# A change to a kernel

A Trainium2 kernel in raw Bass. Each change is traced through the code before it is run; then its result is given, and at the end why.

## The inputs

From the reference program:

~~~python
kernel_name = 'mk_macaron_d1_jaxref_r4_1d1b89'
~~~

The reference program's inputs, by name, type and shape:

~~~text
L0_attn_x: float32 [4, 1024, 256]
L0_attn_Wq: float32 [256, 256]
L0_attn_Wk: float32 [256, 256]
L0_attn_Wv: float32 [256, 256]
L0_attn_Wa: float32 [256, 512]
L0_attn_Wg: float32 [256, 256]
L0_attn_Wo: float32 [256, 256]
L0_attn_ln1_scale: float32 [256]
L0_attn_ln1_bias: float32 [256]
L0_attn_W1: float32 [256, 1024]
L0_attn_b1: float32 [1024]
L0_attn_W2: float32 [1024, 256]
L0_attn_b2: float32 [256]
L0_attn_ln2_scale: float32 [256]
L0_attn_ln2_bias: float32 [256]
L0_ffn_gate_w: float32 [256, 8]
L0_ffn_gate_b: float32 [8]
L0_ffn_w1: float32 [8, 256, 1024]
L0_ffn_b1: float32 [8, 1024]
L0_ffn_w2: float32 [8, 1024, 256]
L0_ffn_b2: float32 [8, 256]
~~~

## The kernel

This version passes the check below. Parts that the changes do not touch are left out, as marked.

~~~python
from contextlib import ExitStack
import concourse.bass as bass
from concourse import mybir
F32 = mybir.dt.float32
F32R = mybir.dt.float32r
BF16 = mybir.dt.bfloat16
I32 = mybir.dt.int32
ALU = mybir.AluOpType
ACT = mybir.ActivationFunctionType
AX = mybir.AxisListType.X
P = 128
BATCH, SEQ, D, F = 4, 1024, 256, 1024
N = BATCH * SEQ
NE, CAP = 8, 160
SLOTS = NE * CAP
KD, KF = D // P, F // P
NT = N // P
BT = 512
# ... lines 19 to 24 stand in the diff
GE = 4
NG = NE // GE
GT = GE * CAP // P
GS = GE * CAP
QT = 2
QW = QT * P
RE, IM, KK, VV, GG, QQ = range(6)
NPR = 6
WE = KD * F + KF * D
# ... lines 34 to 40 left out
STEPS = (
    (2, "load_z", 0), (-1, "wo", 0), (0, "read", 4), (-2, "down", 1), (-2, "gelu", 7), (-1, "load_quarter", 0),
# ... lines 43 to 71 left out
class Chain:
    def __init__(self, eng, sem):
        self.eng, self.sem, self.base, self.n = eng, sem, 0, 0
    def step(self, ins):
        ins.then_inc(self.sem, 1)
        self.n += 1
        return self.n
    def after(self, n=None):
        n = self.n if n is None else n
        self.eng.wait_ge(self.sem, self.base + n)
    def link(self, ins):
        self.step(ins)
        self.after()
# ... lines 85 to 89 left out
        self.turn = i + c // 2
# ... lines 91 to 104 left out
def norm_rows(nc, out, x, mean, rstd):
    return nc.vector.tensor_scalar(out, x, mean, rstd, ALU.subtract, ALU.mult)
def macaron_kernel(nc, x, wq, wk, wv, wa, wg, wo, ln1_s, ln1_b, w1, b1, w2, b2, ln2_s, ln2_b,
                   gate_w, gate_b, ew1, eb1, ew2, eb2, out):
    x_mid = nc.dram_tensor("x_mid", [N, D], F32, kind="Internal").ap()
    z_mid = nc.dram_tensor("z_mid", [N, D], F32, kind="Internal").ap()
    xf = x.rearrange("b s d -> (b s) d")
    outf = out.rearrange("b s d -> (b s) d")
    ctx = ExitStack()
    with ctx:
# ... lines 115 to 121 stand in the diff
            desc=sb("desc", [P, NE], F32),
            first_slot=sb("first_slot", [P, NE], F32),
            tile_no=sb("tile_no", [P, ST], F32),
            tok_t=sb("tok_t", [P, NT], F32),
            tok_p=sb("tok_p", [P, 1], F32),
            not_first=sb("not_first", [P, NE, NT], F32),
            gate_w=sb("gate_w_sb", [P, KD, NE], F32), gate_b=sb("gate_b_sb", [P, NE], F32),
            eb=sb("eb", [NE * KF, P], F32), eb2r=sb("eb2r", [NE * KD, P], F32),
            b1t=sb("b1t", [P, NE * KF], F32), b2t=sb("b2t", [P, NE * KD], F32),
            eps_in=sb("eps_in", [P, ST], F32), eps_ln=sb("eps_ln", [P, ST], F32),
# ... lines 132 to 137 stand in the diff
        w1_h, w1_l = sb("w1_h", [P, KD, F], F32R), sb("w1_l", [P, KD, F], F32R)
        w2_h, w2_l = sb("w2_h", [P, KF, D], F32R), sb("w2_l", [P, KF, D], F32R)
        ring0 = sb("ring0", [P, WE], F32)
        dense = dict(w_in_h=w_in_h, w_in_l=w_in_l, wo_f=wo_f, w1_h=w1_h, w1_l=w1_l,
# ... lines 142 to 153 stand in the diff
        sems = ctx.enter_context(Semaphores(nc))
        def sb(name, shape, dt):
            return ctx.enter_context(nc.sbuf_tensor(f"{name}_{turn}", shape, dt))
        def sem(name):
            return sems.new(f"{name}_{turn}")
        ring = [ring0] + [sb(f"ring{s}", [P, WE], F32) for s in range(1, GE)]
        xg = sb("xg", [P, ST, D], F32)
        xn = sb("xn", [P, 2, D], F32)
        xdt = sb("xdt", [P, KD, SLOTS], F32)
        hid = sb("hid", [P, 2, KF, CAP], F32)
        eot = sb("eot", [P, KD, GS], F32)
        xo = sb("xo", [P, GT, D], F32)
# ... lines 166 to 184 left out
        if first:
            xc = [sb(f"xc{k}", [P, JT, D], F32) for k in range(RB)]
            xs = [xg[:, k * JT:(k + 1) * JT, :] for k in range(2)]
            xso = hot[:].rearrange("p t n -> p (t n)").bitcast(F32)[:, 0:GT * D].rearrange("p (t d) -> p t d", d=D)
            sto, mvo = sb("sto", [P, ST, 6], F32), sb("mvo", [P, ST, 2], F32)
            rso = sb("rso", [P, ST], F32)
            xt = [hid[:, k].rearrange("p m n -> p (m n)")[:, 0:KD * BT].rearrange("p (k n) -> p k n", k=KD)
                  for k in range(2)]
        made = sem("made")
# ... lines 194 to 199 stand in the diff
        w_in = [sem(f"w_in{k}") for k in range(GE)]
        raw_in = [sem(f"raw_in{k}") for k in range(RB)]
        raw_hi = sem("raw_hi")
        raw_done = sem("raw_done")
# ... lines 204 to 247 left out
        def raw_pieces():
            hi, lo = dense["w_in_h"], dense["w_in_l"]
            wa, wk, wv, wg, wq, wo, w1, w2 = dense_src
            for half in range(2):
                c = slice(half * D, (half + 1) * D)
                yield wa[:, c].rearrange("(k p) n -> p k n", p=P), hi[:, :, c], lo[:, :, c]
            for at, w in ((KK, wk), (VV, wv), (GG, wg), (QQ, wq)):
                c = slice(at * D, (at + 1) * D)
                yield w.rearrange("(k p) n -> p k n", p=P), hi[:, :, c], lo[:, :, c]
            for part in range(2):
                c = slice(part * F // 2, (part + 1) * F // 2)
                yield w1[:, c].rearrange("(k p) n -> p k n", p=P), dense["w1_h"][:, :, c], dense["w1_l"][:, :, c]
            for part in range(2):
                c = slice(part * KF // 2, (part + 1) * KF // 2)
                yield (w2[part * F // 2:(part + 1) * F // 2, :].rearrange("(k p) n -> p k n", p=P),
                       dense["w2_h"][:, c, :], dense["w2_l"][:, c, :])
        pieces = list(raw_pieces()) if first else []
        def raw_view(n):
            shape = pieces[n][1].shape
            return xc[n % RB][:].rearrange("p a b -> p (a b)")[:, 0:shape[1] * shape[2]].rearrange(
                "p (k n) -> p k n", k=shape[1])
        @block.sync
        def _(sp):
            if first:
                sp.dma_start(cst["gate_w"][:], gate_w.rearrange("(k p) e -> p k e", p=P)).then_inc(gp_in, 16)
# ... lines 273 to 278 stand in the diff
                        sp.wait_ge(tp_ready, KD * (n - RB + 1))
# ... lines 280 to 285 stand in the diff
                    sp.wait_ge(down_ready, KD * (e - GE + 1))
                sp.dma_start(w1_of(s), ew1[e].rearrange("(k p) f -> p k f", p=P)).then_inc(w_in[s], 16)
                sp.dma_start(w2_of(s), ew2[e].rearrange("(m p) d -> p m d", p=P)).then_inc(w_in[s], 16)
                if first and e == GE - 1:
                    sp.wait_ge(tp_ready, NB * KD)
                    for k in range(RB):
                        sp.wait_ge(z_kept[k], 16 * (NB // RB))
                    wo = dense_src[5]
                    sp.dma_start(dense["wo_f"][:], wo.rearrange("(k p) n -> p k n", p=P)).then_inc(wo_in, 16)
                    for n, (piece, _, _) in enumerate(pieces):
                        if n >= RB:
                            sp.wait_ge(raw_done, n + 1 - RB)
                        sp.dma_start(raw_view(n), piece).then_inc(raw_in[n % RB], 16)
        @block.gpsimd
        def _(pool):
            own = Chain(pool, gps)
            if first:
                def put(t, pattern, base=0, rows=0):
                    own.step(nc.gpsimd.iota(t, pattern=pattern, base=base, channel_multiplier=rows,
                                            allow_small_or_imprecise_dtypes=True))
                own.step(nc.gpsimd.memset(cst["ident"][:], 0.0))
# ... lines 307 to 318 left out
                own.after()
                own.step(nc.gpsimd.affine_select(out=cst["ident"][:], in_=cst["ident"][:], compare_op=ALU.not_equal,
# ... lines 321 to 327 left out
                for n in range(NB):
                    js = slice(n % 2 * JT, (n % 2 + 1) * JT)
                    pool.wait_ge(x_in[n % RB], 16 * (n // RB) + 16)
                    if n >= 2:
                        pool.wait_ge(xs_kept[n % 2], 16 * (n // 2))
                    nc.gpsimd.tensor_tensor(xs[n % 2], xc[n % RB][:],
                                            cst["ln2b"][:].unsqueeze(1).to_broadcast([P, JT, D]),
                                            ALU.add).then_inc(xs_ready, 1)
# ... lines 336 to 361 left out
            if first:
                for k in range(RB):
                    pool.wait_ge(z_kept[k], 16 * (NB // RB))
            for a in range(ST):
                if first:
                    pool.wait_ge(ovar, a + 1)
                    own.link(nc.gpsimd.tensor_tensor(rso[:, a:a + 1], mvo[:, a, 1:2], cst["eps_in"][:, 0:1], ALU.add))
# ... lines 369 to 371 left out
                    scatter(a, dst, xso, scattered)
                    pool.wait_ge(xo_ready, a + 1)
                    scatter(a, z_rows, xo, z_scattered)
                else:
                    pool.wait_ge(xo_ready, a + 1)
                    scatter(a, dst, xo, scattered)
            for k in range(GT):
                pool.wait_ge(scattered[k], 16 * NG)
                if first:
                    pool.wait_ge(z_scattered[k], 16 * NG)
        @block.vector
        def _(v):
            own = Chain(v, dve)
# ... lines 385 to 391 stand in the diff
                def row_stats(n):
                    js = range(n % 2 * JT, (n % 2 + 1) * JT)
                    v.wait_ge(x_in[n % RB], 16 * (n // RB) + 16)
                    if n >= 2:
                        v.wait_ge(xn_ready, n - 1)
                    for t, j in enumerate(js):
                        own.step(V.bn_stats(st[:, j, :], xc[n % RB][:, t, :]))
                    own.after()
# ... lines 400 to 404 left out
                def row_norm(n):
# ... lines 406 to 408 left out
                    for t in range(JT):
                        j = n % 2 * JT + t
                        ins = norm_rows(nc, xc[n % RB][:, t, :], xc[n % RB][:, t, :], mv[:, j, 0:1], rs[:, j:j + 1])
                    ins.then_inc(xn_ready, 1)
                def row_logits(n):
# ... lines 414 to 416 left out
                    V.tensor_tensor(cst["logits"][:, n * JT:(n + 1) * JT, :], lg, gb, ALU.add).then_inc(lg_done, 1)
# ... lines 418 to 432 left out
            V.tensor_tensor(r8[0], lg, wide(top), ALU.subtract).then_inc(shifted, 1)
# ... lines 434 to 478 left out
            own.step(V.scalar_tensor_tensor(ids[0][:], ids[0][:], float(P), ids[2][:], ALU.subtract, ALU.add))
            V.tensor_copy(idx_g[:], ids[1][:]).then_inc(idx_ready, 1)
            own.link(V.tensor_tensor(gate[:], lst[:, 2, :], lst[:, 3, :], ALU.add))
            own.step(V.tensor_copy(idx_s[:], ids[0][:]))
            own.link(V.tensor_tensor(gate[:], gate[:], lst[:, 4, :], ALU.add))
            own.link(V.tensor_scalar(gate[:], gate[:], 0.5, None, ALU.mult))
            for n, tiles in enumerate(BATCHES):
# ... lines 486 to 488 left out
                own.after()
# ... lines 490 to 496 left out
                for a in tiles:
                    if a >= XB:
                        v.wait_ge(gtp_ready, a - XB + 1)
                    norm_rows(nc, xn[:, a % XB, :], xg[:, a, :], mv[:, a, 0:1],
# ... lines 501 to 508 stand in the diff
            for a in range(ST):
                k = a % GT
                v.wait_ge(otp_ready, a + 1)
                if a >= GT:
                    v.wait_ge((z_scattered if first else scattered)[k], 16)
                if not first:
                    V.scalar_tensor_tensor(xo[:, k, :], bank[6 + a % 2][:, 0:D], gate[:, a:a + 1], xg[:, a, :],
                                           ALU.mult, ALU.add).then_inc(xo_ready, 1)
                    continue
                V.scalar_tensor_tensor(xo[:, k, :], bank[6 + a % 2][:, 0:D], gate[:, a:a + 1], xg[:, a, :],
                                       ALU.mult, ALU.add).then_inc(xo_made, 1)
# ... lines 520 to 524 left out
                V.tensor_tensor(xso[:, k, :], xo[:, k, :], cst["ln2b"][:], ALU.add).then_inc(xso_ready, 1)
# ... lines 526 to 529 left out
        def _(act):
            S = nc.scalar
            if first:
                for n in range(NB):
                    rows = slice(n * BT, (n + 1) * BT)
                    act.wait_ge(xs_ready, n + 1)
                    act.dma_start(dst[rows, :].rearrange("(j p) d -> p j d", p=P), xs[n % 2]).then_inc(xs_kept[n % 2], 16)
                    act.wait_ge(xn_ready, n + 1)
                    act.dma_start(z_rows[rows, :].rearrange("(j p) d -> p j d", p=P),
                                  xc[n % RB][:]).then_inc(z_kept[n % RB], 16)
                    for d in range(KD):
                        act.wait_ge(tp_ready, KD * n + d + 1)
                        S.activation(xt[n % 2][:, d, :], bank[4 * (n % 2) + d][:], ACT.Copy).then_inc(xt_ready, 1)
            act.wait_ge(shifted, 1)
            S.activation(r8[2], r8[0], ACT.Exp).then_inc(exped, 1)
            def turn_in(a):
                act.wait_ge(gtp_ready, a + 1)
                S.activation(xdt[:, :, a * P:(a + 1) * P],
                             bank[6 + a % 2][:, 0:KD * P].rearrange("p (k n) -> p k n", k=KD),
                             ACT.Copy).then_inc(xdt_ready, 1)
            def up(e):
                for m in range(KF):
                    b = m % 4
                    act.wait_ge(up_ready[b], 2 * e + m // 4 + 1)
                    S.activation(hid[:, e % 2, m, :], bank[b][:, 0:CAP], ACT.Gelu_apprx_tanh,
                                 bias=cst["b1t"][:, e * KF + m:e * KF + m + 1]).then_inc(gelu_done[b], 1)
            def down(e):
                if e >= GE:
                    act.wait_ge(otp_ready, -(-(e - GE + 1) * CAP // P))
                for d in range(KD):
                    act.wait_ge(down_ready, e * KD + d + 1)
                    S.activation(eot[:, d, slots(e)], bank[4 + d][:, 0:CAP], ACT.Identity,
                                 bias=cst["b2t"][:, e * KD + d:e * KD + d + 1]).then_inc(eo_done, 1)
# ... lines 563 to 567 left out
        def _(pe):
            T = nc.tensor
            ident = cst["ident"]
            if first:
# ... lines 572 to 574 left out
                T.transpose(bank[4][:, NE * KF:NE * (KF + KD)], cst["eb2r"][:],
                            ident[0:NE * KD, 0:NE * KD]).then_inc(bt_ready, 1)
# ... lines 577 to 603 left out
            T.matmul(bank[3][:, NT * NE:2 * NT * NE], cst["ones"][:], m2, start=True, stop=True).then_inc(count_ready, 1)
# ... lines 605 to 617 left out
            def up(e):
# ... lines 619 to 623 left out
                for m in range(KF):
# ... lines 625 to 627 left out
                    for k in range(KD):
                        ins = T.matmul(bank[b][:, 0:CAP], w1_of(s)[:, k, m * P:(m + 1) * P],
                                       xdt[:, k, e * CAP:(e + 1) * CAP], start=k == 0, stop=k == KD - 1)
                    ins.then_inc(up_ready[b], 1)
            def down(e):
# ... lines 633 to 636 left out
                for d in range(KD):
                    for m in range(KF):
                        ins = T.matmul(bank[4 + d][:, 0:CAP], w2_of(e % GE)[:, m, d * P:(d + 1) * P],
                                       hid[:, e % 2, m, :], start=m == 0, stop=m == KF - 1)
                    ins.then_inc(down_ready, 1)
            def turn_out(a):
                pe.wait_ge(eo_done, KD * (-(-(a + 1) * P // CAP)))
                if a > 1:
                    pe.wait_ge(xo_made if first else xo_ready, a - 1)
                else:
                    pe.wait_ge(xdt_ready, ST)
                c = slice(a % GT * P, (a % GT + 1) * P)
                for d in range(KD):
                    ins = T.transpose(bank[6 + a % 2][:, d * P:(d + 1) * P], eot[:, d, c], ident[:])
                ins.then_inc(otp_ready, 1)
# ... lines 652 to 658 stand in the diff
            return ctx.enter_context(nc.sbuf_tensor(name, shape, dt))
        def sem(name):
# ... lines 661 to 667 stand in the diff
        kv = [sb(f"kv{k}", [P, KD, BT]) for k in range(2)]
        qg = [sb(f"qg{k}", [P, KD, BT]) for k in range(2)]
        ta, tb, tg, tc, td = (sb(f"t_{k}", [P, KD, BT]) for k in "abgcd")
        carry = sb("carry", [P, KD, 3])
# ... lines 672 to 678 stand in the diff
        ht_h, ht_l = sb("ht_h", [P, KF, QW], F32R), sb("ht_l", [P, KF, QW], F32R)
# ... lines 680 to 686 stand in the diff
        tiny, quarter, minus_one = sb("tiny", [P, 1]), sb("quarter", [P, 1]), sb("minus_one", [P, JT])
        spare, spare_v = sb("spare", [P, 3]), sb("spare_w", [P, 1])
        stq = [sb(f"stq{k}", [P, QT, 6]) for k in range(3)]
        shq = [sb(f"shq{k}", [P, QT]) for k in range(2)]
        mvq = [sb(f"mvq{k}", [P, QT, 2]) for k in range(3)]
        rsq = [sb(f"rsq{k}", [P, QT]) for k in range(3)]
# ... lines 693 to 698 stand in the diff
        xr_in = [sem(f"xr_in{k}") for k in range(2)]
        o_stored = sem("o_stored")
        zh_ready = sem("zh_ready")
        proj_ready = [sem(f"proj_ready{k}") for k in range(2)]
# ... lines 703 to 711 left out
        n_ready, nt_ready, yf_ready, yt_ready = sem("n_ready"), sem("nt_ready"), sem("yf_ready"), sem("yt_ready")
# ... lines 713 to 717 left out
        def wait(eng, s, value):
            if not isinstance(value, int) or value > 0:
                eng.wait_ge(s, value)
        def is_first(b):
            return isinstance(b.i, int) and b.c == 0
        def steps(b, n):
            for k, name, j in STEPS:
                if n is None or 0 <= n + k < NB:
                    yield name, b.plus(k), j
        def run(eng, do, own, per):
            def go(b, n):
                for name, at, j in steps(b, n):
                    if name in do:
                        do[name](at, j)
# ... lines 732 to 738 left out
        def _(sp):
            def load_z(b, j):
                rows = z_mid[b.n * BT:(b.n + 1) * BT, :].rearrange("(j p) d -> p j d", p=P)
                if b.n >= 3:
# ... lines 743 to 757 stand in the diff
                wait(sp, x_ready, 2 * b.n - 1 + q)
                sp.dma_start(xr[q][:], xrows).then_inc(xr_in[q], 16)
            run(sp, dict(load_z=load_z, load_quarter=load_quarter), Chain(sp, gps), 0)
            sp.dma_start(ring0[:, 0:KD * F].rearrange("p (k f) -> p k f", k=KD),
                         ew1[0].rearrange("(k p) f -> p k f", p=P)).then_inc(ring_in, 16)
            sp.dma_start(ring0[:, KD * F:WE].rearrange("p (m d) -> p m d", m=KF),
                         ew2[0].rearrange("(m p) d -> p m d", p=P)).then_inc(ring_in, 16)
            sp.wait_ge(ring_in, 32)
        @block.gpsimd
        def _(pool):
# ... lines 768 to 775 left out
            own.after()
            G.memset(rsq[0][:], 0.0).then_inc(par_ready, 1)
            def power(rs, mv, eps, n, done, shift=None):
                own.step(G.tensor_tensor(rs[:], mv[:, :, 1], cst[eps][:, 0:n], ALU.add))
# ... lines 780 to 803 left out
        def _(v):
# ... lines 805 to 807 left out
            def stats(src, st, mv, n, done):
                for t in range(n):
                    own.step(V.bn_stats(st[:, t, :], src(t)))
                own.after()
                V.memset(spare_v[:], 0.0)
                for t in range(n):
                    ins = V.bn_aggr(mv[:, t, :], st[:, t, :])
                    if t < n - 1:
                        own.step(ins)
# ... lines 817 to 823 stand in the diff
                                             ALU.subtract))
                for k in range(KD):
                    v.wait_ge(zh_ready, b.n * KD + (k + 1))
                    V.tensor_tensor(zt_l[:, k, :], proj[k][:], zt_h[:, k, :].bitcast(F32),
                                    ALU.subtract).then_inc(proj_read[k], 1)
            def fold(b, j):
# ... lines 830 to 832 left out
                at = 1 + 3 * h
                if i == 1:
                    v.wait_ge(proj_read[0], use + (at + 2))
                    v.wait_ge(proj_ready[1], use + (at + 2))
                    V.tensor_tensor(k, k, proj[1][:], ALU.mult).then_inc(proj_read[1], 1)
                if i == 2:
                    v.wait_ge(proj_read[0], use + (at + 3))
                    v.wait_ge(proj_ready[1], use + (at + 3))
                    V.tensor_tensor(g, g, proj[1][:], ALU.mult).then_inc(proj_read[1], 1)
            def bits(t):
                return t.bitcast(I32)
            def size(b, j):
                for h in range(KD):
                    v.wait_ge(squares, b.n * 2 + (h + 1))
                    V.tensor_tensor(ta[:, h, :], ta[:, h, :], tb[:, h, :], ALU.add).then_inc(m2_ready, 1)
# ... lines 848 to 850 left out
            def denominator(b, j):
                own.after()
                for h in range(KD):
                    v.wait_ge(rho, b.n * 2 + (h + 1))
                    V.tensor_tensor(tc[:, h, :], tc[:, h, :], ta[:, h, :], ALU.add).then_inc(den_done, 1)
            def tangent(b, h):
                v.wait_ge(inverted, b.n * 2 + (h + 1))
                own.step(V.tensor_tensor(td[:, h, :], tc[:, h, :], tb[:, h, :], ALU.mult))
                V.tensor_tensor(tb[:, h, :], im[:, h, :], tb[:, h, :], ALU.mult).then_inc(im_used, 1)
                v.wait_ge(im_used, b.n * 2 + (h + 1))
                V.scalar_tensor_tensor(tb[:, h, :], td[:, h, :], 2.0, tb[:, h, :], ALU.subtract,
                                       ALU.mult).then_inc(t_done, 1)
            def phase(b, j):
                for h in range(KD):
                    first = 0.0 if b.par == 0 else carry[:, h, 0:1]
                    v.wait_ge(angle, b.n * 2 + (h + 1))
                    V.tensor_tensor_scan(td[:, h, :], tb[:, h, :], tb[:, h, :], first, ALU.add,
                                         ALU.add).then_inc(phi, 1)
            def whole(b, j):
                for h in range(KD):
                    v.wait_ge(rounded, b.n * 2 + (h + 1))
                    V.scalar_tensor_tensor(tb[:, h, :], td[:, h, :], TURN, bits(tc[:, h, :]), ALU.mult,
                                           ALU.subtract).then_inc(frac, 1)
# ... lines 874 to 887 left out
            def scan(b, part):
                k = kv[b.par]
                out, src = (k, ta) if part == 0 else (ta, tb)
                own.after()
                for h in hs:
                    first = 0.0 if b.par == 0 else carry[:, h, 1 + part:2 + part]
                    own.step(V.tensor_tensor_scan(out[:, h, :], tg[:, h, :], src[:, h, :], first, ALU.mult, ALU.add))
            def rotate(b, j):
                k = kv[b.par]
                own.after()
                if b.par == 0:
                    own.step(V.tensor_copy(carry[:, :, 1:2], k[:, :, BT - 1:BT]))
                    own.step(V.tensor_copy(carry[:, :, 2:3], ta[:, :, BT - 1:BT]))
                    own.after()
                own.step(V.tensor_tensor(k[:], k[:], td[:], ALU.mult))
                own.step(V.tensor_tensor(ta[:], ta[:], tc[:], ALU.mult))
            def gated(b, part):
                k, g = kv[b.par], qg[b.par]
                if part == 0:
                    own.after()
                    V.tensor_tensor(k[:], k[:], ta[:], ALU.add).then_inc(rotated, 1)
                    v.wait_ge(rotated, b.n + 1)
                    wait(v, wo_ready, b.n * 2)
# ... lines 911 to 916 stand in the diff
                V.tensor_tensor(vn[:], o_attn[:].rearrange("p (t d) -> p t d", t=QT), zb[b.n % 3][:, q * QT:(q + 1) * QT, :],
                                ALU.add).then_inc(o_attn_read, 1)
                v.wait_ge(o_attn_read, quarter_no + 1)
                wait(v, rstd[0], quarter_no)
                stats(lambda t: vn[:, t, :], stq[0], mvq[0], QT, var[0])
            def mix_split(b, q):
# ... lines 923 to 929 stand in the diff
                pair = slice(2 * m, 2 * m + 2)
                V.tensor_tensor(ht_l[:, pair, :], hf[m % 2][:], ht_h[:, pair, :].bitcast(F32),
                                ALU.subtract).then_inc(h_split, 1)
            def out_stats(b, q):
                quarter_no = b.n * 2 + q
                o = o_ffn[:].rearrange("p (t d) -> p t d", t=QT)
                v.wait_ge(down_ready, quarter_no + 1)
                stats(lambda t: o[:, t, :], stq[1], mvq[1], QT, var[1])
                v.wait_ge(var[1], quarter_no + 1)
                wait(v, o_stored, quarter_no * 16)
                wait(v, x3_ready, quarter_no)
                for t in range(QT):
                    ins = V.scalar_tensor_tensor(xo[:, t, :], o[:, t, :], mvq[1][:, t, 0:1], ln2s_b[:],
                                                 ALU.subtract, ALU.mult)
# ... lines 944 to 946 left out
            def out_norm(b, q):
                quarter_no = b.n * 2 + q
                v.wait_ge(o_ffn_read, quarter_no + 1)
                v.wait_ge(rstd[1], quarter_no + 1)
# ... lines 951 to 957 left out
                v.wait_ge(x_ready, quarter_no + 1)
                wait(v, rstd[2], quarter_no)
                stats(lambda t: xo[:, t, :], stq[2], mvq[2], QT, var[2])
            def logits(b, q):
                v.wait_ge(lgq_ready, b.n * 2 + (q + 1))
                V.tensor_tensor(cst["logits"][:, bass.ds(b.n * JT + q * QT, QT), :],
                                turn_x[:, 0:QT * NE].rearrange("p (t e) -> p t e", e=NE),
                                cst["gate_b"][:].unsqueeze(1).to_broadcast([P, QT, NE]), ALU.add).then_inc(lgq_done, 1)
# ... lines 966 to 973 left out
        def _(act):
            S = nc.scalar
            own = Chain(act, actc)
            act.wait_ge(par_ready, 1)
            def norm_rows_act(out, x, rs, shift, n, done):
                for t in range(n):
                    ins = S.activation(out[:, t, :], x[:, t, :], ACT.Identity, scale=rs[:, t:t + 1],
                                       bias=shift[:, t:t + 1])
# ... lines 982 to 987 left out
            def next_norm(b, q):
                act.wait_ge(rstd[2], b.n * 2 + (q + 1))
                wait(act, x3t_ready, b.n * 2 + q)
                norm_rows_act(x3, xo, rsq[2], shq[1], QT, x3_ready)
            def z_turn(b, j):
                for k in range(KD):
                    act.wait_ge(proj_ready[k], b.n * 7 + 1)
                    S.activation(zt_h[:, k, :], proj[k][:], ACT.Copy).then_inc(zh_ready, 1)
            def read(b, j):
# ... lines 997 to 999 left out
                at = b.n * 7 + (1 + 3 * h + i + 1)
                act.wait_ge(proj_ready[0], at)
                if i == 0:
                    if later:
                        wait(act, gate_done, b.n)
                    S.activation(re[:, h, :], proj[0][:], ACT.Copy).then_inc(proj_read[0], 1)
                    act.wait_ge(proj_ready[1], at)
                    if later:
                        wait(act, im_used, b.n * 2 + (h - 1))
                    S.activation(im[:, h, :], proj[1][:], ACT.Copy).then_inc(proj_read[1], 1)
                if i == 1:
                    if b.c > 1 or not isinstance(b.i, int):
                        wait(act, yg_done, b.n * 2 + (h - 3))
                    S.activation(k, proj[0][:], ACT.Copy).then_inc(proj_read[0], 1)
                if i == 2:
                    S.activation(g, proj[0][:], ACT.Silu).then_inc(proj_read[0], 1)
            def square(b, j):
                act.wait_ge(proj_read[0], b.n * 7 + 5)
                act.wait_ge(proj_read[1], b.n * 7 + 5)
                wait(act, rotated, b.n)
                for h in range(KD):
                    own.step(S.activation(ta[:, h, :], re[:, h, :], ACT.Square))
                    S.activation(tb[:, h, :], im[:, h, :], ACT.Square).then_inc(squares, 1)
            def root(b, j):
                for h in range(KD):
                    act.wait_ge(m2_ready, b.n * 2 + (h + 1))
                    S.activation(ta[:, h, :], ta[:, h, :], ACT.Sqrt, bias=tiny[:, 0:1]).then_inc(rho, 1)
            def inverse(b, j):
# ... lines 1028 to 1030 left out
                for h in range(KD):
                    own.after(own.n - 1 + h)
                    S.activation(tb[:, h, :], tb[:, h, :], ACT.Abs_reciprocal_sqrt).then_inc(inverted, 1)
            def gate_half(b, j):
                act.wait_ge(rho, b.n * 2 + KD)
                S.activation(tg[:], ta[:], ACT.Sigmoid).then_inc(half_ready, 1)
            def phase(b, j):
                for h in range(KD):
                    act.wait_ge(t_done, b.n * 2 + (h + 1))
                    S.activation(tb[:, h, :], tb[:, h, :], ACT.Arctan, scale=-1.0).then_inc(angle, 1)
                own.step(S.activation(spare[:, 0:1], tiny[:], ACT.Silu))
            def rounding(b, j):
                for h in range(KD):
                    act.wait_ge(phi, b.n * 2 + (h + 1))
                    S.activation(tc[:, h, :].bitcast(I32), td[:, h, :], ACT.Copy, scale=TURN).then_inc(rounded, 1)
            def whole(b, j):
                act.wait_ge(frac, b.n * 2 + KD)
                own.step(S.activation(td[:], tb[:], ACT.Abs))
                own.step(S.activation(tc[:], tb[:], ACT.Sin, scale=TWO_PI))
                own.after(own.n - 1)
                S.activation(td[:], td[:], ACT.Sin, scale=-TWO_PI, bias=quarter[:, 0:1]).then_inc(trig, 1)
            def back(b, j):
# ... lines 1053 to 1072 stand in the diff
                    ins = S.activation(hf[m % 2][:, t, :], upb[m % 2][:, t * QW:(t + 1) * QW],
                                       ACT.Gelu_apprx_tanh, bias=b1_t[:, 2 * m + t:2 * m + t + 1])
                    own.step(ins)
                own.after()
                S.activation(ht_h[:, 2 * m:2 * m + 2, :], hf[m % 2][:], ACT.Copy).then_inc(gelu_done[m % 2], 1)
            def next_turn(b, q):
                quarter_no = b.n * 2 + q
                act.wait_ge(x3t_ready, quarter_no + 1)
                wait(act, lgq_ready, quarter_no)
                S.activation(x3t[:].rearrange("p k n -> p (k n)"), turn_x[:], ACT.Copy).then_inc(x3t_done, 1)
            run(act, dict(mix_norm=mix_norm, next_norm=next_norm, z_turn=z_turn, read=read, back=back, square=square, root=root, inverse=inverse, phase=phase, rounding=rounding, turns=whole,
                          gate_half=gate_half, mix_turn=mix_turn, gelu=gelu, next_turn=next_turn), own,
                2 * (13 + (JT - 1) + 2 * (3 + KF + 2 * (QT - 1))))
        @block.tensor
        def _(pe):
            T = nc.tensor
            pe.wait_ge(par_ready, 1)
            def split_matmul(out, left, right, start, stop):
                T.matmul(out, left[0], right[0], start=start, stop=False)
                T.matmul(out, left[0], right[1], start=False, stop=False)
                return T.matmul(out, left[1], right[0], start=False, stop=stop)
            def z_turn(b, j):
                pe.wait_ge(z_in[b.n % 3], b.n // 3 * 16 + 16)
                for k in range(KD):
                    wait(pe, proj_read[k], b.n * 7)
                    for t in range(JT):
                        ins = T.transpose(proj[k][:, t * P:(t + 1) * P], zb[b.n % 3][:, t, k * P:(k + 1) * P], ident[:])
                    ins.then_inc(proj_ready[k], 1)
            def project(b, j):
# ... lines 1102 to 1104 left out
                for n in range(2):
                    wait(pe, proj_read[n], b.n * 7 + (1 + 3 * h + i))
                    c = slice((2 * i + n) * D + h * P, (2 * i + n) * D + (h + 1) * P)
                    for k in range(KD):
# ... lines 1109 to 1116 stand in the diff
                    c = slice((q * QT + t) * P, (q * QT + t + 1) * P)
                    for k in range(KD):
                        ins = T.matmul(o_attn[:, t * D:(t + 1) * D], yo[:, k, c], wo_f[:, k, :], start=k == 0,
                                       stop=k == KD - 1)
                ins.then_inc(wo_ready, 1)
# ... lines 1122 to 1128 stand in the diff
                                          ident[:])
                ins.then_inc(nt_ready, 1)
            def up(b, j):
                q, m = divmod(j, KF // 2)
                if m == 0:
                    pe.wait_ge(yt_ready, b.n * 2 + (q + 1))
                wait(pe, gelu_done[m % 2], b.n * 4 + (2 * q + m // 2))
                for t in range(2):
                    c = slice((2 * m + t) * P, (2 * m + t + 1) * P)
                    for k in range(KD):
                        ins = split_matmul(upb[m % 2][:, t * QW:(t + 1) * QW], (w1_h[:, k, c], w1_l[:, k, c]),
                                           (yt_h[q][:, k, :], yt_l[:, k, :]), k == 0, k == KD - 1)
# ... lines 1141 to 1146 stand in the diff
                    o = o_ffn[:, t * D:(t + 1) * D]
                    for m in range(KF):
                        if t == 0 and m % 2 == 0:
                            pe.wait_ge(h_split, b.n * 8 + (4 * q + m // 2 + 1))
                        split_matmul(o, (ht_h
[:, m, c], ht_l[:, m, c]), (w2_h[:, m, :], w2_l[:, m, :]), m == 0, False)
# ... lines 1153 to 1160 stand in the diff
                pe.wait_ge(x3_ready, quarter_no + 1)
                wait(pe, lgq_done, quarter_no)
                for k in range(KD):
                    for t in range(QT):
                        ins = T.transpose(turn_x[:, k * QW + t * P:k * QW + (t + 1) * P], x3[:, t, k * P:(k + 1) * P],
                                          ident[:])
                ins.then_inc(x3t_ready, 1)
            def logits(b, q):
                pe.wait_ge(x3t_done, b.n * 2 + (q + 1))
                for t in range(QT):
                    for k in range(KD):
                        ins = T.matmul(turn_x[:, t * NE:(t + 1) * NE], x3t[:, k, t * P:(t + 1) * P],
                                       cst["gate_w"][:, k, :], start=k == 0, stop=k == KD - 1)
                ins.then_inc(lgq_ready, 1)
            run(pe, dict(z_turn=z_turn, project=project, wo=wo, mix_turn=mix_turn, up=up, down=down,
# ... lines 1176 to 1194 left out
~~~

## The check

Each version is built for the chip and then run in the instruction-level simulator with its race detector on. The run must end, and the outputs must be finite and agree with the reference within bounds. A version can fail by a data race, a semaphore race, a deadlock, NaN or inf, wrong values, a read of memory that it has not written, or a refusal by the build. The simulator fills memory that was never written with NaN and refuses most reads of bytes that still belong to an earlier tile.

## Change 1, to the kernel above

~~~diff
--- before.py
+++ after.py
@@ -19,6 +19,7 @@
 JT = BT // P
 NB = N // BT
 XB = 2
+W1_PIECES = (6, 7)
 RB = 4
 ST = SLOTS // P
 BATCHES = (range(0, 2), range(2, 5), range(5, ST))
@@ -115,7 +116,7 @@
         def sb(name, shape, dt, c=ctx):
             return c.enter_context(nc.sbuf_tensor(name, shape, dt))
         cst = dict(
-            ident=sb("ident", [P, P], F32), ident_r=sb("ident_r", [P, P], F32R),
+            ident=sb("ident", [P, P], F32),
             iota_p=sb("iota_p", [P, P], F32),
             before=sb("before", [P, P], F32),
             ones=sb("ones", [P, P], F32),
@@ -132,6 +133,7 @@
             minus_half=sb("minus_half", [P, ST], F32),
             logits=sb("logits", [P, NT, NE], F32),
             ln2b=sb("ln2b", [P, D], F32),
+            ln1s=sb("ln1s", [P, KD], F32), ln1b=sb("ln1b", [P, KD], F32), b1=sb("b1_t", [P, KF], F32),
         )
         w_in_h, w_in_l = sb("w_in_h", [P, KD, NPR * D], F32R), sb("w_in_l", [P, KD, NPR * D], F32R)
         wo_f = sb("wo_f", [P, KD, D], F32)
@@ -142,12 +144,12 @@
                      w2_h=w2_h, w2_l=w2_l)
         dense_src = (wa, wk, wv, wg, wq, wo, w1, w2)
         bank = [ctx.enter_context(nc.psum_tensor(f"bank{k}", [P, 512], F32)) for k in range(8)]
-        expert_half_step(nc, 0, xf, x_mid, z_mid, ln2_b, bank, cst, ring0, gate_w, gate_b, ew1, eb1, ew2, eb2, dense,
-                         dense_src)
-        attention(nc, x_mid, z_mid, outf, bank, cst, dense, ring0, ew1, ew2, b1, b2, ln1_s, ln1_b, ln2_s, ln2_b)
+        expert_half_step(nc, 0, xf, x_mid, z_mid, (ln2_b, ln1_s, ln1_b, b1), bank, cst, ring0, gate_w, gate_b, ew1, eb1,
+                         ew2, eb2, dense, dense_src)
+        attention(nc, x_mid, z_mid, outf, bank, cst, dense, ring0, ew1, ew2, w1, b2, ln1_b, ln2_s)
         expert_half_step(nc, 1, outf, outf, None, None, bank, cst, ring0, gate_w, gate_b, ew1, eb1, ew2, eb2, None,
                          None)
-def expert_half_step(nc, turn, src, dst, z_rows, shift_row, bank, cst, ring0, gate_w, gate_b, ew1, eb1, ew2, eb2,
+def expert_half_step(nc, turn, src, dst, z_rows, norms, bank, cst, ring0, gate_w, gate_b, ew1, eb1, ew2, eb2,
                      dense, dense_src):
     first = turn == 0
     with ExitStack() as ctx:
@@ -194,6 +196,7 @@
         gp_in = sem("gp_in")
         x_in = [sem(f"x_in{k}") for k in range(RB)]
         z_kept, xs_kept = [sem(f"z_kept{k}") for k in range(RB)], [sem(f"xs_kept{k}") for k in range(2)]
+        ln1_in = sem("ln1_in")
         xo_made, row_in, wo_in = sem("xo_made"), sem("row_in"), sem("wo_in")
         xs_ready, ovar, orstd, xso_ready = sem("xs_ready"), sem("ovar"), sem("orstd"), sem("xso_ready")
         z_scattered = [sem(f"z_scattered{k}") for k in range(GT)]
@@ -273,6 +276,7 @@
                 sp.dma_start(cst["gate_b"][:], gate_b.partition_broadcast(P)).then_inc(gp_in, 16)
                 sp.dma_start(cst["eb"][:], eb1.rearrange("e (m p) -> (e m) p", p=P)).then_inc(gp_in, 16)
                 sp.dma_start(cst["eb2r"][:], eb2.rearrange("e (m p) -> (e m) p", p=P)).then_inc(gp_in, 16)
+                shift_row, ln1_s, ln1_b, b1 = norms
                 sp.dma_start(cst["ln2b"][:], shift_row.partition_broadcast(P)).then_inc(row_in, 16)
                 for n in range(NB):
                     if n >= RB:
@@ -280,6 +284,10 @@
                         sp.wait_ge(z_kept[n % RB], 16 * (n // RB))
                     sp.dma_start(xc[n % RB][:], src[n * BT:(n + 1) * BT, :].rearrange("(j p) d -> p j d", p=P)).then_inc(
                         x_in[n % RB], 16)
+            if first:
+                for name, w in (("ln1s", ln1_s), ("ln1b", ln1_b), ("b1", b1)):
+                    sp.dma_start(cst[name][:], w.rearrange("(k p) -> p k", p=P),
+                                 allow_slow_non_contiguous=True).then_inc(ln1_in, 16)
             for e in range(0 if first else 1, NE):
                 s = e % GE
                 if e >= GE:
@@ -385,7 +393,6 @@
             V = nc.vector
             if first:
                 v.wait_ge(made, 1)
-                own.link(V.tensor_copy(cst["ident_r"][:], cst["ident"][:]))
                 v.wait_ge(bt_ready, 1)
                 own.step(V.tensor_copy(cst["b1t"][:], bank[4][:, 0:NE * KF]))
                 V.tensor_copy(cst["b2t"][:], bank[4][:, NE * KF:NE * (KF + KD)]).then_inc(bt_done, 1)
@@ -501,8 +508,21 @@
                               rs[:, a:a + 1]).then_inc(gxn_ready, 1)
             if first:
                 v.wait_ge(wo_in, 16)
+            if first:
+                v.wait_ge(ln1_in, 48)
             for n, (_, hi, lo) in enumerate(pieces):
                 v.wait_ge(raw_in[n % RB], 16 * (n // RB + 1))
+                if n in W1_PIECES:
+                    raw = raw_view(n)
+                    for k in range(KD):
+                        ins = V.tensor_scalar(hi[:, k, :], raw[:, k, :], cst["ln1s"][:, k:k + 1], None, ALU.mult)
+                    ins.then_inc(raw_hi, 1)
+                    v.wait_ge(raw_hi, n + 1)
+                    for k in range(KD):
+                        ins = V.scalar_tensor_tensor(lo[:, k, :], raw[:, k, :], cst["ln1s"][:, k:k + 1],
+                                                     hi[:, k, :].bitcast(F32), ALU.mult, ALU.subtract)
+                    ins.then_inc(raw_done, 1)
+                    continue
                 V.tensor_copy(hi, raw_view(n)).then_inc(raw_hi, 1)
                 v.wait_ge(raw_hi, n + 1)
                 V.tensor_tensor(lo, raw_view(n), hi.bitcast(F32), ALU.subtract).then_inc(raw_done, 1)
@@ -652,7 +672,7 @@
             do = dict(turn_in=turn_in, up=up, down=down, turn_out=turn_out)
             for name, n in expert_steps():
                 do[name](n)
-def attention(nc, x_mid, z_mid, outf, bank, cst, dense, ring0, ew1, ew2, b1, b2, ln1_s, ln1_b, ln2_s, ln2_b):
+def attention(nc, x_mid, z_mid, outf, bank, cst, dense, ring0, ew1, ew2, w1, b2, ln1_b, ln2_s):
     with ExitStack() as ctx:
         sems = ctx.enter_context(Semaphores(nc))
         def sb(name, shape, dt=F32):
@@ -661,7 +681,7 @@
             return sems.new(name)
         w_in_h, w_in_l, wo_f = (dense[k] for k in ("w_in_h", "w_in_l", "wo_f"))
         w1_h, w1_l, w2_h, w2_l = (dense[k] for k in ("w1_h", "w1_l", "w2_h", "w2_l"))
-        ident, ident_r = cst["ident"], cst["ident_r"]
+        ident = cst["ident"]
         zb = [sb(f"zb{k}", [P, JT, D]) for k in range(3)]
         zt_h, zt_l = sb("zt_h", [P, KD, BT], F32R), sb("zt_l", [P, KD, BT], F32R)
         re, im = sb("re", [P, KD, BT]), sb("im", [P, KD, BT])
@@ -672,7 +692,6 @@
         yo = sb("yo", [P, KD, BT])
         xr = [sb(f"xr{k}", [P, QT, D]) for k in range(2)]
         vn = sb("vn", [P, QT, D])
-        yf = sb("yf", [P, KD, QW])
         yt_h = [sb(f"yt_h{k}", [P, KD, QW], F32R) for k in range(2)]
         yt_l = sb("yt_l", [P, KD, QW], F32R)
         hf = [sb(f"hf{k}", [P, 2, QW]) for k in range(2)]
@@ -680,7 +699,10 @@
         xo = sb("xq", [P, QT, D])
         x3 = sb("x3", [P, QT, D])
         x3t = sb("x3t", [P, KD, QW])
-        ln1s_t, ln1b_t, b1_t = sb("ln1s_t", [P, KD]), sb("ln1b_t", [P, KD]), sb("b1_tt", [P, KF])
+        b1_t = cst["b1"]
+        scale_f, scale_h = sb("scale_f", [P, KD, P]), sb("scale_h", [P, KD, P], F32R)
+        scale_l = sb("scale_l", [P, KD, P], F32R)
+        ln1b_raw = sb("ln1b_raw", [64, D])
         ln2s_b = sb("ln2s_b", [P, D])
         b2_raw, b2_hl = sb("b2_raw", [64, D]), sb("b2_hl", [P, D], F32R)
         b2_up, ones_r = sb("b2_up", [64, D], F32R), sb("ones_r", [P, P], F32R)
@@ -693,6 +715,8 @@
         proj = bank[0:2]
         upb = bank[2:4]
         turn_n, turn_x, o_attn, o_ffn = bank[4:8]
+        w1_in, b1_ready, b1_done = sem("w1_in"), sem("b1_ready"), sem("b1_done")
+        w1_raw = ring0[:, 0:KD * F].rearrange("p (k f) -> p k f", k=KD)
         par_in, par_ready, ring_in = sem("par_in"), sem("par_ready"), sem("ring_in")
         dve, actc, gps = sem("dve_own"), sem("act_own"), sem("gps_own")
         z_in = [sem(f"z_in{k}") for k in range(3)]
@@ -743,15 +767,12 @@
                     sp.wait_ge(o_attn_read, 2 * (b.n - 2))
                 sp.dma_start(zb[b.n % 3][:], rows).then_inc(z_in[b.n % 3], 16)
                 if is_first(b):
-                    sp.dma_start(ln1s_t[:], ln1_s.rearrange("(k p) -> p k", p=P),
-                                 allow_slow_non_contiguous=True).then_inc(par_in, 16)
-                    sp.dma_start(ln1b_t[:], ln1_b.rearrange("(k p) -> p k", p=P),
-                                 allow_slow_non_contiguous=True).then_inc(par_in, 16)
-                    sp.dma_start(b1_t[:], b1.rearrange("(k p) -> p k", p=P),
-                                 allow_slow_non_contiguous=True).then_inc(par_in, 16)
                     sp.dma_start(ln2s_b[:], ln2_s.partition_broadcast(P)).then_inc(par_in, 16)
                     sp.dma_start(b2_raw[0:1, :], b2.partition_broadcast(1)).then_inc(par_in, 16)
                     sp.dma_start(b2_raw[32:33, :], b2.partition_broadcast(1)).then_inc(par_in, 16)
+                    sp.dma_start(ln1b_raw[0:1, :], ln1_b.partition_broadcast(1)).then_inc(par_in, 16)
+                    sp.dma_start(ln1b_raw[32:33, :], ln1_b.partition_broadcast(1)).then_inc(par_in, 16)
+                    sp.dma_start(w1_raw, w1.rearrange("(k p) f -> p k f", p=P)).then_inc(w1_in, 16)
             def load_quarter(b, q):
                 r = bass.ds(b.n * BT + q * QW, QW)
                 xrows = x_mid[r, :].rearrange("(j p) d -> p j d", p=P)
@@ -817,7 +838,14 @@
                 ins.then_inc(done, 1)
             def z_low(b, j):
                 if is_first(b):
-                    v.wait_ge(par_in, 16 * 6)
+                    v.wait_ge(par_in, 16 * 5)
+                    own.step(V.tensor_tensor(b2_raw[0:1, :], b2_raw[0:1, :], ln1b_raw[0:1, :], ALU.add))
+                    own.link(V.tensor_tensor(b2_raw[32:33, :], b2_raw[32:33, :], ln1b_raw[32:33, :], ALU.add))
+                    for k in range(KD):
+                        own.step(V.tensor_scalar(scale_f[:, k, :], ident[:], cst["ln1s"][:, k:k + 1], None, ALU.mult))
+                    own.after()
+                    own.link(V.tensor_copy(scale_h[:], scale_f[:]))
+                    own.step(V.tensor_tensor(scale_l[:], scale_f[:], scale_h[:].bitcast(F32), ALU.subtract))
                     own.step(V.tensor_copy(b2_hl[0:1, :], b2_raw[0:1, :]))
                     own.link(V.tensor_copy(b2_up[32:33, :], b2_raw[32:33, :]))
                     own.link(V.tensor_tensor(b2_hl[32:33, :], b2_raw[32:33, :], b2_up[32:33, :].bitcast(F32),
@@ -911,6 +939,9 @@
                     V.tensor_tensor(yo[:], k[:], g[:], ALU.mult).then_inc(yg_done, 2)
             def mix_stats(b, q):
                 quarter_no = b.n * 2 + q
+                if is_first(b) and q == 0:
+                    v.wait_ge(b1_ready, 1)
+                    V.tensor_tensor(b1_t[:], b1_t[:], o_ffn[:, 0:KF], ALU.add).then_inc(b1_done, 1)
                 v.wait_ge(wo_ready, quarter_no + 1)
                 v.wait_ge(z_in[b.n % 3], b.n // 3 * 16 + 16)
                 wait(v, nt_ready, quarter_no)
@@ -923,7 +954,8 @@
                 quarter_no = b.n * 2 + q
                 v.wait_ge(yf_ready, quarter_no + 1)
                 wait(v, down_ready, quarter_no)
-                V.tensor_tensor(yt_l[:], yf[:], yt_h[q][:].bitcast(F32), ALU.subtract).then_inc(yt_ready, 1)
+                V.tensor_tensor(yt_l[:], turn_n[:].rearrange("p (k n) -> p k n", k=KD), yt_h[q][:].bitcast(F32),
+                                ALU.subtract).then_inc(yt_ready, 1)
             def split(b, j):
                 q, m = divmod(j, KF // 2)
                 v.wait_ge(gelu_done[m % 2], b.n * 4 + (2 * q + m // 2 + 1))
@@ -1053,20 +1085,13 @@
                 own.step(S.activation(spare[:, 1:2], tiny[:], ACT.Gelu_apprx_tanh))
             def mix_turn(b, q):
                 quarter_no = b.n * 2 + q
-                if is_first(b):
-                    act.wait_ge(par_in, 16 * 6)
                 act.wait_ge(nt_ready, quarter_no + 1)
-                wait(act, yt_ready, quarter_no)
                 wait(act, down_ready, quarter_no - 1)
-                for out in (yf, yt_h[q]):
-                    for k in range(KD):
-                        ins = S.activation(out[:, k, :], turn_n[:, k * QW:(k + 1) * QW], ACT.Identity,
-                                           scale=ln1s_t[:, k:k + 1], bias=ln1b_t[:, k:k + 1])
-                        if out is yf or k < KD - 1:
-                            own.step(ins)
-                ins.then_inc(yf_ready, 1)
+                S.activation(yt_h[q][:].rearrange("p k n -> p (k n)"), turn_n[:], ACT.Copy).then_inc(yf_ready, 1)
             def gelu(b, j):
                 q, m = divmod(j, KF // 2)
+                if is_first(b) and j == 0:
+                    act.wait_ge(b1_done, 1)
                 act.wait_ge(up_ready[m % 2], b.n * 4 + (2 * q + m // 2 + 1))
                 wait(act, h_split, b.n * 8 + (4 * q + (m - 1 if m > 1 else 0)))
                 for t in range(2):
@@ -1109,8 +1134,17 @@
                         ins = split_matmul(proj[n][:], (w_in_h[:, k, c], w_in_l[:, k, c]),
                                            (zt_h[:, k, :], zt_l[:, k, :]), k == 0, k == KD - 1)
                     ins.then_inc(proj_ready[n], 1)
+            def hidden_bias():
+                pe.wait_ge(w1_in, 16)
+                for m in range(KF):
+                    for k in range(KD):
+                        ins = T.matmul(o_ffn[:, m:m + 1], w1_raw[:, k, m * P:(m + 1) * P], cst["ln1b"][:, k:k + 1],
+                                       start=k == 0, stop=k == KD - 1)
+                ins.then_inc(b1_ready, 1)
             def wo(b, q):
                 quarter_no = b.n * 2 + q
+                if is_first(b) and q == 0:
+                    hidden_bias()
                 pe.wait_ge(yg_done, b.n * 2 + 2)
                 wait(pe, o_attn_read, quarter_no)
                 for t in range(QT):
@@ -1122,7 +1156,7 @@
             def mix_turn(b, q):
                 quarter_no = b.n * 2 + q
                 pe.wait_ge(n_ready, quarter_no + 1)
-                wait(pe, yf_ready, quarter_no)
+                wait(pe, yt_ready, quarter_no)
                 for k in range(KD):
                     for t in range(QT):
                         ins = T.transpose(turn_n[:, k * QW + t * P:k * QW + (t + 1) * P], vn[:, t, k * P:(k + 1) * P],
@@ -1141,6 +1175,8 @@
                 ins.then_inc(up_ready[m % 2], 1)
             def down(b, q):
                 quarter_no = b.n * 2 + q
+                if is_first(b) and q == 0:
+                    pe.wait_ge(b1_done, 1)
                 wait(pe, o_ffn_read, quarter_no)
                 for t in range(QT):
                     c = slice(t * P, (t + 1) * P)
@@ -1153,8 +1189,9 @@
                     T.matmul(o, ones_r[:], b2_hl[:], start=False, stop=False)
                     for k in range(KD):
                         part = o[:, k * P:(k + 1) * P]
-                        T.matmul(part, yt_h[q][:, k, c], ident_r[:], start=False, stop=False)
-                        ins = T.matmul(part, yt_l[:, k, c], ident_r[:], start=False, stop=k == KD - 1)
+                        T.matmul(part, yt_h[q][:, k, c], scale_h[:, k, :], start=False, stop=False)
+                        T.matmul(part, yt_h[q][:, k, c], scale_l[:, k, :], start=False, stop=False)
+                        ins = T.matmul(part, yt_l[:, k, c], scale_h[:, k, :], start=False, stop=k == KD - 1)
                 ins.then_inc(down_ready, 1)
             def next_turn(b, q):
                 quarter_no = b.n * 2 + q
~~~

### Trace

1. Hunks in order.
- `W1_PIECES = (6, 7)` is added.
- `ident_r` is dropped. `cst` gains `ln1s`, `ln1b` [128,2] and `b1` [128,8].
- Call signatures change; new semaphore `ln1_in`; three SP loads increment it.
- The DVE copy into `ident_r` goes.
- The piece loop scales pieces 6 and 7 by `ln1s` (`raw_hi`, `raw_done`).
- Attention: `yf`, `ln1s_t`, `ln1b_t` go; `scale_f/h/l`, `ln1b_raw`, `w1_raw` (a view of `ring0`), `w1_in`, `b1_ready`, `b1_done` are added.
- `load_z`: five `par_in` DMAs plus the `w1_raw` load.
- `z_low`: b2 += ln1b, and the diagonal scale is built.
- `mix_stats`: `b1_t` += `o_ffn[:, 0:8]` (bank 7).
- `mix_split` reads `turn_n` (bank 4) instead of `yf`.
- ACT `mix_turn` becomes one Copy; `gelu` waits on `b1_done`.
- PE: `hidden_bias`; `mix_turn` waits on `yt_ready`; `down` waits on `b1_done` and uses `scale_h/l`.

2. Algebra. With n the normalised row, y = n·s + b. Then y@w1 + b1 = n@(s·w1) + (b@w1 + b1), and the residual is n@diag(s) + b. Pieces 0-1 are `wa`, 2-5 are wk, wv, wg, wq, 6-7 are `w1`, 8-9 are `w2`, so `W1_PIECES` names the right pieces. `"(k p) -> p k"` places element k·128+p at [p,k], matching `"(k p) n -> p k n"` for `w1`. In `down`, the output column j of `part` receives yt[j]·scale[j,j], and scale[j,j] = s[k·128+j]. The bias b enters through `b2_raw`. `hidden_bias` puts Σ w1[k·128+p, m·128+j]·b[k·128+p] on partition j, column m, the layout of `b1`. The rounding of `lo` is fp32-level. Values agree.

3. Piece loop counts. n=6: two `tensor_scalar`, the last increments `raw_hi` to 7, and `v.wait_ge(raw_hi, 7)` follows. The VectorE queue is strict FIFO per the Trainium skill's "PSUM — Partial Sum Buffer" page, so the increment on the last covers k=0. `raw_done` reaches 7 once. n=7 gives 8, n=9 gives 10; SP's `raw_done >= n+1-RB` is unchanged. `ln1_in` gets 3×16 = 48 and only the full 48 is awaited before `ln1s` is read.

4. `ln1b` and `b1` are first read in attention, by PE and DVE. DVE waited on `ln1_in` 48 in the first phase; the block boundary lines are left out. `w1_raw` overwrites `ring0`, which phase 0 read in its own block; that boundary is likewise left out.

5. `ring0` inside attention. Question: is the final reload `ew1[0]` into `ring0[:, 0:KD*F]` ordered after the `w1_raw` write and the `hidden_bias` reads? SP's last `load_quarter` (n=7, q=1) waits `x_ready >= 14`. `x_ready` comes from DVE `out_norm`, after `out_stats` waited `down_ready`, which a PE matmul later than `hidden_bias` increments. Matmuls complete in program order, and PE waited `w1_in` 16 first. The chain closes.

6. `par_in`: `ln2s_b`, two `b2_raw`, two `ln1b_raw` = 80 = `16 * 5`. The removed `act.wait_ge(par_in, 96)` guarded ACT's `ln1s_t`, `ln1b_t`, `b1_t`; ACT now reads only `b1_t`, behind `b1_done`.

7. `z_low` neighbours. The adds start both inputs at partition 0, then both at 32: same quadrant, rows written by the DMAs. `own.link` waits for both before `b2_raw` is copied. `scale_f` is followed by `own.after()`, `scale_h` by `link`, `scale_l` by the later links. PE reads `scale_*` in `down` behind `h_split` and `yt_ready`, later DVE increments. Six extra `own` steps occur only under `is_first`. Any handling of `base` and `per` in `run` would be in its left-out lines; ACT's `per` stays `2 * (13 + (JT - 1) + 2 * (3 + KF + 2 * (QT - 1)))`, which step 10 takes up.

8. Bank 7. `hidden_bias` runs eight groups in sequence, each with `start` on k=0; a later start clears bits only, and finished columns keep their data. DVE reads after `b1_ready` 1. PE's first `down` waits `b1_done` 1 before overwriting. `wo` meanwhile writes bank 6. Wait order: PE `wo(0,0)` needs only `w1_in`, issued at the first `load_z`; DVE `mix_stats` already waited on `wo_ready` there. No cycle.

9. Bank 4. ACT copies after `nt_ready >= q+1` and increments `yf_ready`; DVE reads after `yf_ready >= q+1`; PE overwrites for quarter q after `yt_ready >= q`. Quarter 1: PE waits for DVE's read of quarter 0; ACT waits for PE. The three engines are serialised. The dropped `wait(act, yt_ready, quarter_no)` now follows through `nt_ready`. `yt_h[q]` reuse keeps `down_ready >= quarter_no - 1`. DVE has one PSUM input. A new PE-on-DVE wait could cycle if `mix_split(q-1)` stood after something needing `nt_ready(q)`; ACT formerly waited on the same `yt_ready` at the same step name, and the `STEPS` order is mostly left out.

10. ACT's own count per block, old code. `square`: 2 steps. `inverse`: `own.after(own.n - 1 + h)` implies 2 steps in the left-out lines. `phase`: 1. `whole`: 2. `back`: 1 shown. That is 8 printed or implied. `gelu`: 2 per call × 8 calls = 16 = 2·KF. Old `mix_turn`: both `yf` writes and the k=0 `yt_h` write = 3 per quarter. `norm_rows_act` twice per quarter with n=QT matches `2 * (QT - 1)`. So the quarter term `3 + KF + 2 * (QT - 1)` decomposes exactly: 3 is `mix_turn`, the outer 2 is quarters per block, the leading 2 is blocks per trip. The new `mix_turn` makes no `own.step`, yet no hunk alters the constant. The real count falls by 3×2×2 = 12 per trip: constant 2·(16+26) = 84 against 72, if 13+3 matched before.

11. Does the constant matter? `Chain.after` waits `self.base + n`; `is_first` tests `isinstance(b.i, int)`, `steps` accepts `n is None`, and `bass.ds` appears, so a runtime loop exists and `per` is the argument that can advance `base` per trip. The rest of `run` (732-738) is left out. The term 13 exceeds the 8 counted in step 10, so the constant does not reduce to the printed steps: 13 + 3 = 16 against 8, a gap of 8, and `(JT - 1)` suggests a four-row norm that no printed ACT step performs. A constant that already overshoots in passing code would be unused. With NB = 8 and `if b.n >= 3:` in `load_z`, `b.n` is a Python integer there, which points to fully unrolled steps. `zb[b.n % 3]` indexes a Python list on PE, DVE and SP, and `z_in[b.n % 3]` likewise, which needs an integer `b.n`. This corrects the inference of a live loop: the steps are unrolled and `per` looks vestigial.

12. Space: `yf` frees 2 KiB, `ident_r` 0.5 KiB; the scales add 3 KiB and `ln1b_raw` 1 KiB. The total cannot be formed; growth is about 1.5 KiB. Legality: float32r outputs from DVE `tensor_scalar` and a one-column fp32 matmul; the Trainium skill does not say that either is refused.

13. Weighing. The stale `per` would deadlock only in a runtime loop, which the list indexing argues against. The riskiest new access is the DVE read of `turn_n`, closed by `v.wait_ge(yf_ready, quarter_no + 1)` and `wait(pe, yt_ready, quarter_no)`. Residual risks are space and the unseen step order. The forecast is a pass.

Verdict before the run: it passes the check (chance of passing: 66 in 100).

### Result

The version passed the check.

## Why change 1 passed

A near version failed with a data race:

~~~text
PsumBankConflict: PSUM bank conflict (core 0): Activation READ(bank5) and the earlier PE WRITE(bank5) both use PSUM bank 5, partitions 0-31, and nothing orders them: the earlier instruction is PE instruction #308 and engine Activation is only synchronized with PE instructions through #298.
Prior Instruction I-1501 :  PE Matmult out=[dt.float32@bank5_set+260:[[512, 128], [1, 1]]] in=[dt.float32@ln1b_set+1:[[2, 128], [1, 1]], dt.float32@xc3_0_set+512:[[1024, 128], [1, 128]]] start_tensor_calc=False stop_tensor_calc=True tile_size=(128, 128) tile_position=(0, 0) 
[cut]
~~~

From that version to this one (the hunks that bear on the fault; 6 others are left out):

~~~diff
--- before.py
+++ after.py
@@ -529,8 +527,4 @@
                 v.wait_ge(raw_hi, n + 1)
                 V.tensor_tensor(lo, raw_view(n), hi.bitcast(F32), ALU.subtract).then_inc(raw_done, 1)
-            if first:
-                v.wait_ge(b1_ready, 2)
-                V.tensor_tensor(cst["b1"][:], cst["b1"][:], bank[5][:, 256:256 + KF], ALU.add).then_inc(b1_done, 1)
-                v.wait_ge(b1_done, 1)
             for a in range(ST):
                 k = a % GT
@@ -676,21 +670,8 @@
                     ins = T.transpose(bank[6 + a % 2][:, d * P:(d + 1) * P], eot[:, d, c], ident[:])
                 ins.then_inc(otp_ready, 1)
-            def hidden_bias():
-                pe.wait_ge(ln1_in, 48)
-                for i, n in enumerate(W1_PIECES):
-                    pe.wait_ge(raw_in[n % RB], 16 * (n // RB + 1))
-                    raw = raw_view(n)
-                    for m in range(KF // 2):
-                        at = 256 + i * KF // 2 + m
-                        for k in range(KD):
-                            ins = T.matmul(bank[5][:, at:at + 1], raw[:, k, m * P:(m + 1) * P],
-                                           cst["ln1b"][:, k:k + 1], start=k == 0, stop=k == KD - 1)
-                    ins.then_inc(b1_ready, 1)
             do = dict(turn_in=turn_in, up=up, down=down, turn_out=turn_out)
             for name, n in expert_steps():
                 do[name](n)
-                if first and (name, n) == ("down", 2):
-                    hidden_bias()
-def attention(nc, x_mid, z_mid, outf, bank, cst, dense, ring0, ew1, ew2, b1, b2, ln1_s, ln1_b, ln2_s, ln2_b):
+def attention(nc, x_mid, z_mid, outf, bank, cst, dense, ring0, ew1, ew2, w1, b2, ln1_b, ln2_s):
     with ExitStack() as ctx:
         sems = ctx.enter_context(Semaphores(nc))
@@ -956,4 +940,7 @@
             def mix_stats(b, q):
                 quarter_no = b.n * 2 + q
+                if is_first(b) and q == 0:
+                    v.wait_ge(b1_ready, 1)
+                    V.tensor_tensor(b1_t[:], b1_t[:], o_ffn[:, 0:KF], ALU.add).then_inc(b1_done, 1)
                 v.wait_ge(wo_ready, quarter_no + 1)
                 v.wait_ge(z_in[b.n % 3], b.n // 3 * 16 + 16)
@@ -1146,6 +1135,15 @@
                                            (zt_h[:, k, :], zt_l[:, k, :]), k == 0, k == KD - 1)
                     ins.then_inc(proj_ready[n], 1)
+            def hidden_bias():
+                pe.wait_ge(w1_in, 16)
+                for m in range(KF):
+                    for k in range(KD):
+                        ins = T.matmul(o_ffn[:, m:m + 1], w1_raw[:, k, m * P:(m + 1) * P], cst["ln1b"][:, k:k + 1],
+                                       start=k == 0, stop=k == KD - 1)
+                ins.then_inc(b1_ready, 1)
             def wo(b, q):
                 quarter_no = b.n * 2 + q
+                if is_first(b) and q == 0:
+                    hidden_bias()
                 pe.wait_ge(yg_done, b.n * 2 + 2)
                 wait(pe, o_attn_read, quarter_no)
@@ -1178,4 +1176,6 @@
             def down(b, q):
                 quarter_no = b.n * 2 + q
+                if is_first(b) and q == 0:
+                    pe.wait_ge(b1_done, 1)
                 wait(pe, o_ffn_read, quarter_no)
                 for t in range(QT):
~~~

The riskiest addition is the group of `hidden_bias` matmuls, which needs a PSUM bank that no other engine is using.

The near version ran it after `("down", 2)` into `bank[5][:, at:at + 1]`, columns 256 to 263. I-1501 writes `bank5_set+260` from `xc3_0` and `ln1b_set+1`: i=1, m=0, k=1, the tenth such matmul, which fits #308 against #298. The ACT read is likely `bank[4 + d][:, 0:CAP]` for e=2, d=1. It waits for `down_ready >= 6`, which says nothing about later matmuls. Columns 0 to 159 and 260 are disjoint, but the rule is per bank and quadrant. The message says so, and the Trainium skill's "PSUM — Partial Sum Buffer" agrees: a different address in the same bank and quadrant still collides.

That ACT read also stands in the passing kernel, where these matmuls no longer follow it; the waits of the next expert `down` are not printed.

This version writes `o_ffn[:, m:m + 1]`, bank 7, before the first attention `down` uses it, and no printed ACT line of attention reads that bank. `v.wait_ge(b1_ready, 1)` puts the DVE read after all 16 matmuls. `pe.wait_ge(b1_done, 1)` holds the first overwrite until that read ends. A chip run: not run.

The trace in hindsight. Step 8 decided it: bank 7, `b1_ready`, `b1_done`. Step 13 ranked the `turn_n` read as riskiest; the near version broke on the bank of `hidden_bias`.

Step 8 is false in "PE `wo(0,0)` needs only `w1_in`": after `hidden_bias`, `wo` also waits for `yg_done >= 2`. That wait comes after the `b1_ready` increment, so no cycle follows.

Steps 4, 5 and 10 rested on left-out lines: block boundaries, the `x_ready` increment, ACT's own steps. Step 11 guessed that `per` is unused. The counts 84, 72, 80, 48 and 14 recount correctly. The pass settles space, the step order and that the unchanged `per` does no harm in the simulator; it does not show why.

To carry over. When a one-off matmul is put into spare columns of a PSUM bank, list every other engine's access to that bank and quadrant and find the semaphore or barrier that orders each before or after it; disjoint columns do not separate them. Check also that the bank's next regular writer waits for the read of the one-off result.
